# A change to a kernel

A Trainium2 kernel in Tile. Each change is traced through the code before it is run; then its result is given, and at the end why.

## The inputs

The reference program's inputs, by name, type and shape:

~~~text
x: float32 [8, 256, 512]
fside_S2_0: float32 [256]
ctx_2048: float32 [8, 256, 512]
mask_BxSx4224_bf0: bool [8, 256, 1056]
L0_attn_Wq: float32 [512, 512]
L0_attn_Wk: float32 [128, 512]
L0_attn_Wv: float32 [128, 512]
L0_attn_Wo: float32 [512, 512]
L0_attn_lambda_q1: float32 [16]
L0_attn_lambda_k1: float32 [16]
L0_attn_lambda_q2: float32 [16]
L0_attn_lambda_k2: float32 [16]
L0_attn_ln_w: float32 [32]
L0_xattn_k: float32 [32, 512]
L0_ffn_gate_up_proj: float32 [8, 704, 512]
L0_ffn_down_proj: float32 [8, 512, 352]
L0_ffn_router_w: float32 [8, 512]
L1_attn_w_qkv: float32 [1536, 512]
L1_attn_w_o: float32 [512, 512]
L1_xattn_wq: float32 [512, 512]
L1_xattn_wk: float32 [512, 512]
L1_xattn_wv: float32 [512, 512]
L1_xattn_wo: float32 [512, 512]
L1_ffn_W_gate: float32 [16, 512]
L1_ffn_W_qkv: float32 [1536, 512]
~~~

## The kernel

This version passes the check below. Parts that the changes do not touch are left out, as marked.

~~~python
import math
from bisect import insort
from contextlib import ExitStack
import concourse.bass as bass
import concourse.tile as tile
from concourse import mybir
from concourse._compat import with_exitstack
from concourse.masks import make_identity
F32 = mybir.dt.float32
BF16 = mybir.dt.bfloat16
AF = mybir.ActivationFunctionType
ALU = mybir.AluOpType
AX = mybir.AxisListType
PSUM = bass.MemoryType.PSUM
P = 128
B, S, D = 8, 256, 512
NT = B * S // P
TPG = 4
NG = NT // TPG
GT = TPG * P
KB = D // P
# ... lines 22 to 27 left out
NH = S // NHEAD
# ... lines 29 to 31 left out
NB = 2 * B * S // P + E - 1
NS = 2 * B * S // P + E // 2
ROWS = B * S + P
# ... lines 35 to 37 left out
def decoder_kernel(ctx: ExitStack, tc: tile.TileContext, a: dict, out: bass.AP):
# ... lines 39 to 43 left out
    small = ctx.enter_context(tc.tile_pool(name="small", bufs=4))
# ... lines 45 to 69 left out
    ctx_d = dram.tile([P, KB, B * S], F32, tag="ctx_d", name="ctx_d")
# ... lines 71 to 77 left out
    def toeplitz(h):
        flat = filters[h].rearrange("m c -> (m c)")[KPAD - D :]
        return flat.rearrange("(m c) -> m c", c=KPAD - 1)[:, :D]
    flip = [0]
    def evacuate(dst, src):
        flip[0] ^= 1
        if flip[0]:
            nc.scalar.copy(dst, src)
        else:
            nc.vector.tensor_copy(dst, src)
    def wait_for(ins, name, reason):
        tc.add_manual_dep(
            ins,
            name,
            mybir.DependencyInfo(mybir.DependencyClass.Sync, mybir.DependencyReason.DATA),
            reason=reason,
        )
    def load_w(slot, at, src, cols, behind=None):
        view = slot[:, at : at + KB * cols].rearrange("p (k c) -> p k c", k=KB)
        ins = nc.sync.dma_start(out=view, in_=src.rearrange("(k p) c -> p k c", p=P))
        if behind:
            wait_for(ins.ins, behind, "not among the tokens' transfers")
        return view
    def rsqrt(dst, src, scale):
        n = dst.shape[-1]
        nc.gpsimd.tensor_scalar(dst, src, scale, EPS, ALU.mult, ALU.add)
        nc.gpsimd.tensor_tensor(dst, dst, neg_half[:, :n], ALU.pow)
    def moments(mv, src):
        st = small.tile([P, 6], F32, tag="bn_st", name="bn_st")
        nc.vector.bn_stats(out=st, in_=src)
        nc.vector.bn_aggr(out=mv, in_=st)
    def norm_later(dst, src, later=lambda f: f()):
        mv = small.tile([P, 2], F32, tag="bn_mv", name="bn_mv")
        moments(mv, src)
        rstd = small.tile([P, 1], F32, tag="rstd", name="rstd")
        later(lambda: rsqrt(rstd, mv[:, 1:2], 1.0))
        return lambda: nc.vector.tensor_scalar(
            dst, src, mv[:, 0:1], rstd, ALU.subtract, ALU.mult
        )
    def layernorm(dst, src):
        norm_later(dst, src)()
    def transpose(psum, dst, src, tag="tr"):
        pt = psum.tile([P, KB, P], F32, tag=tag, name="pt")
        for k in range(KB):
            nc.tensor.transpose(pt[:, k, :], src[:, k * P : (k + 1) * P], ident)
        evacuate(dst, pt)
    def project(ps, lhsT, rhs, n=KB):
        for k in range(n):
            nc.tensor.matmul(ps, lhsT=lhsT(k), rhs=rhs(k), start=(k == 0), stop=(k == n - 1))
    def columns_by_block(ps, dst, w, n, rhs):
        for k in range(KB):
            nc.tensor.matmul(
                ps[32 * k : 32 * k + 32, :],
                lhsT=w[:, n * k : n * k + 32],
                rhs=rhs(k),
                start=True,
                stop=True,
            )
        nc.scalar.copy(dst, ps)
    def sum_of_blocks(dst, pt, parts):
        for i in range(pt.shape[1]):
            nc.tensor.transpose(pt[:, i, :], parts[:, i * P : (i + 1) * P], ident)
        n = dst.shape[2]
        nc.vector.tensor_reduce(
            dst, pt.rearrange("p t (k r n) -> p t r n k", k=KB, n=n)[:, :, 0], AX.X, ALU.add
        )
    MM, TR = 0.86, 0.45
    def product_steps(tile, lhsT, rhs, done, cost=MM):
        ps = []
        def step(k):
            if k == 0:
                ps.append(tile())
            nc.tensor.matmul(
                ps[0], lhsT=lhsT(k), rhs=rhs(k), start=(k == 0), stop=(k == KB - 1)
            )
            if k == KB - 1:
                done(ps[0])
        return [(cost, lambda k=k: step(k)) for k in range(KB)]
    def turned(pools, dst, src, tag="mm"):
        pt = pools.tile([P, KB, P], F32, tag=tag, name="pt")
        for k in range(KB):
            nc.tensor.transpose(pt[:, k, :], src[:, k * P : (k + 1) * P], ident)
        nc.scalar.copy(dst, pt)
    def turned_group(work, pools, g):
        xT = []
        def step(ti):
            if ti == 0:
                xT.append(work.tile([P, KB, GT], F32, tag="xT", name="xT", bufs=1))
            turned(pools, xT[0][:, :, ti * P : (ti + 1) * P], x[g * TPG + ti])
        return xT, [(0, [(TR, lambda ti=ti: step(ti))]) for ti in range(TPG)]
    def add_norm_later(work, t, ps, at):
        r = work.tile([P, D], F32, tag="row", name="res", bufs=3)
        nc.vector.tensor_tensor(r, ps, x[t], ALU.add)
        at(1, "mid", norm_later(x[t], r, lambda f: at(0, "end", f)))
    class Pipeline:
        def __init__(self):
            self.steps = []
        def push(self, *stages):
            self.steps.append(list(stages))
            for step in reversed(self.steps):
                step.pop(0)()
            self.steps = [step for step in self.steps if step]
        def flush(self):
            while self.steps:
                for step in reversed(self.steps):
                    step.pop(0)()
                self.steps = [step for step in self.steps if step]
    def diff_attention():
        st0 = ctx.enter_context(ExitStack())
        wpool = st0.enter_context(tc.tile_pool(name="w_diff", bufs=1))
        w = wpool.tile([P, 7168], F32, tag="w", name="w_l0")
        wk = load_w(w, 2048, a["L0_attn_Wk"], P)
        wq_in = load_w(w, 0, a["L0_attn_Wq"], D)
        load_x(range(2, TPG))
        wv = load_w(w, 2560, a["L0_attn_Wv"], P)
        wo = w[:, 3072:5120].rearrange("p (k c) -> p k c", k=KB)
        for t in range(4):
            nc.sync.dma_start(
                out=wo[32 * t : 32 * t + 32],
                in_=a["L0_attn_Wo"][P * t : P * (t + 1), :].rearrange("(k d) c -> d k c", d=32),
            )
        lnw = const.tile([P, 1], F32, tag="lnw", name="lnw")
        for i in range(4):
            nc.sync.dma_start(out=lnw[32 * i : 32 * (i + 1), :], in_=a["L0_attn_ln_w"].unsqueeze(1))
        lv = const.tile([P, 4, HD0], F32, tag="lv", name="lv")
        for i, n in enumerate(("q1", "k1", "q2", "k2")):
            nc.sync.dma_start(
                out=lv[:, i, :],
                in_=a[f"L0_attn_lambda_{n}"].unsqueeze(0).broadcast_to([P, HD0]),
            )
        load_x(range(TPG, NT))
        spread_filters()
        wq = w[:, 5120:7168].rearrange("p (k c) -> p k c", k=KB)
        for i in range(KB):
            dst = wq[:, :, i * P : (i + 1) * P].rearrange("p k (n d) -> p k n d", d=HD0)
            src = wq_in.rearrange("p k (n i d) -> p k i n d", i=4, d=HD0)[:, :, i]
            for k in range(KB):
                if i % 2:
                    nc.vector.tensor_copy(dst[:, k], src[:, k])
                else:
                    nc.gpsimd.tensor_copy(dst[:, k], src[:, k])
        half = const.tile([P, 2], F32, tag="half", name="half")
        for i in range(2):
            nc.vector.tensor_reduce(
                half[:, i : i + 1],
                ident.rearrange("p (s i d) -> p s i d", i=2, d=HD0)[:, :, i, :],
                AX.XY,
                ALU.add,
            )
        quad = const.tile([P, 4], F32, tag="quad", name="quad")
        nc.vector.tensor_reduce(quad, ident.rearrange("p (t d) -> p t d", t=4), AX.X, ALU.add)
        nc.vector.tensor_scalar(
            wo, wo, lnw, 1.0 - LAMBDA_INIT, ALU.mult, ALU.mult
        )
        lam = const.tile([P, 4], F32, tag="lam", name="lam")
        lp = const.tile([P, 2, HD0], F32, tag="lp", name="lp")
        for i in range(2):
            nc.vector.tensor_tensor(lp[:, i, :], lv[:, 2 * i, :], lv[:, 2 * i + 1, :], ALU.mult)
        nc.vector.tensor_reduce(lam[:, 0:2], lp, AX.X, ALU.add)
        nc.scalar.activation(lam[:, 0:2], lam[:, 0:2], AF.Exp)
        nc.vector.tensor_tensor(lam[:, 2:3], lam[:, 1:2], lam[:, 0:1], ALU.subtract)
        nlam = const.tile([P, 1], F32, tag="nlam", name="nlam")
        nc.vector.tensor_scalar(nlam, lam[:, 2:3], LAMBDA_INIT, None, ALU.subtract)
        clear_slots(wpool)
        def prepare(work, pools, g, at, here):
            qT = work.tile([P, KB, GT], F32, tag="qT", name="qT")
            kz = work.tile([P, 2, GT], F32, tag="kz", name="kz")
            v = work.tile([P, TPG, P], F32, tag="v", name="v", bufs=3)
            xT, turns = turned_group(work, pools, g)
            batches = [slice(b * S, (b + 1) * S) for b in range(2)]
            def values(ti, ps=[]):
                if ti == 0:
                    ps.append(pools.tile([P, TPG, P], F32, tag="mm", name="ps_v"))
                project(
                    ps[-1][:, ti, :],
                    lambda k: xT[0][:, k, ti * P : (ti + 1) * P],
                    lambda k: wv[:, k, :],
                )
                if ti == TPG - 1:
                    nc.scalar.copy(v, ps.pop())
            values_steps = [(MM, lambda ti=ti: values(ti)) for ti in range(TPG)]
            def keys(tokens):
                def done(ps):
                    for i in range(2):
                        nc.scalar.mul(kz[:, i, tokens], ps, half[:, i : i + 1])
                n = tokens.stop - tokens.start
                return product_steps(
                    lambda: pools.tile([P, n], F32, tag="mm", name="ps_k"),
                    lambda k: wk[:, k, :],
                    lambda k: xT[0][:, k, tokens],
# ... lines 268 to 270 left out
            if g:
                need = turns + [(0, values_steps), (0, keys(slice(0, GT)))]
            else:
                need = turns[:2] + [(0, keys(batches[0]))]
                need += [(3, steps) for _, steps in turns[2:]]
                need += [(8, keys(batches[1])), (9, values_steps)]
            for b, tokens in enumerate(batches):
                for c, first in enumerate((0, 1, 4, 5)):
                    block = feature_block(pools, qT, xT, wq, 0, c, HD0**-0.5, tokens)
                    need.append((8 * b + first, block))
            need.sort(key=lambda piece: piece[0])
            if g == NG - 1:
                for t in range(2):
                    load_context(work, t)
                for t in range(NT):
                    slot = 16 * g + 6 + t
                    at(slot - here, "fill", [(TR, lambda t=t: turn_context(work, pools, t))])
            return (
                need,
                lambda rows, c, at, n: qT[rows, c // 4 * 2 + c % 2, at : at + n],
                lambda rows, c, at, n: kz[rows, c // 2 % 2, at : at + n],
# ... lines 292 to 297 left out
        def turn_context(work, pools, t):
            c = work.tile([P, KB, P], F32, tag="cT", name="cT")
            turned(pools, c, cx.pop(t))
# ... lines 301 to 303 left out
        def gather(work, pools, at, yT, n, c, o, r):
# ... lines 305 to 309 left out
            d = work.tile([P, S], F32, tag="second", name="second")
# ... lines 311 to 315 left out
            def sums():
                ps = pools.tile([P, 2, 4], F32, tag="mm", name="ps_ss")
# ... lines 318 to 328 left out
                at(1, "fill", [(TR / 2, lambda: scale(wide))])
            def scale(wide):
                pt = pools.tile([P, 2, P], F32, tag="mm", name="pt_rr")
# ... lines 332 to 336 left out
                if k == 1:
                    last.extend(out_tile(work, pools, 2 * n + i, yT, at) for i in range(2))
                    for steps in last:
                        at(0, "fill", steps[: KB - 1])
                elif k == KB - 1:
                    for steps in last:
                        at(0, "fill", steps[KB - 1 :])
# ... lines 344 to 346 left out
        def squares(n):
            n = n % 2 * KB * S
            return w[:, n : n + KB * S].rearrange("p (k s) -> p k s", k=KB)
        def out_tile(work, pools, t, yT, at):
            return out_block(pools, yT, t % 2, wo, lambda ps: add_norm_later(work, t, ps, at))
        def finish(work, pools, t0, yT, at):
            cost = 2 * (0.4 + TR + KB * MM)
# ... lines 354 to 362 left out
            means = work.tile([P, S], F32, tag="means", name="means", bufs=1)
            def sums():
                ps = pools.tile([P, S], F32, tag="mm", name="ps_ss")
# ... lines 366 to 376 left out
                pt = pools.tile([P, 2, P], F32, tag="mm", name="pt_ss")
# ... lines 378 to 386 left out
            def roots(i, rr):
# ... lines 388 to 396 left out
                at(apart + 1, "fill", [(TR, lambda: scaled(i))])
            def scaled(i):
                pt = pools.tile([P, KB, P], F32, tag="mm", name="pt_rr")
# ... lines 400 to 413 left out
    def long_conv(router, load_experts, xh, ch, ps_t, meanwhile):
        skip = a["fside_S2_0"]
        with ExitStack() as st:
# ... lines 417 to 420 left out
            sk = work.tile([P, S], F32, tag="skip", name="skip", bufs=1)
            nc.sync.dma_start(out=sk, in_=skip.unsqueeze(0).broadcast_to([P, S]))
            tokens = ctx_d.rearrange("p k (b i s) -> p k b i s", b=B, i=2)
            for i in range(2):
                for k in range(KB):
                    nc.sync.dma_start(out=ch[i][:, k], in_=tokens[:, k, :, i, :])
# ... lines 427 to 500 left out
        at = pool.tile([P, m], F32, tag="fm_at", name="fm_at")
# ... lines 502 to 528 left out
    def experts(rt):
# ... lines 530 to 540 left out
        def load_gu_last(pieces):
            k = KB - 1
            gu[k] = [p[:, : E * FF].rearrange("p (e c) -> p e c", c=FF) for p in pieces]
# ... lines 544 to 553 left out
        before = rt.tile([P, P], F32, tag="before", name="before")
# ... lines 555 to 558 left out
        slots = rt.tile([P, 2, NT], mybir.dt.int32, tag="slots", name="slots")
# ... lines 560 to 574 left out
        def router(work, rows_late):
# ... lines 576 to 598 left out
            def route(ps_t, xv, half):
                tiles = list(range(half, NT, 2))
# ... lines 601 to 621 left out
                def logits():
                    pt = ps_t.tile([P, PH // 2, P], F32, tag="tr", name="pt_r")
                    i, rows = part.pop()
                    sum_of_blocks(raw[:, i : i + PH // 2, :], pt, rows)
                def token_tile(i, pool):
# ... lines 627 to 636 left out
                    xn.append(r)
# ... lines 638 to 642 left out
                    if (i + 1) % (PH // 2) == 0:
                        j = i + 1 - PH // 2
                        rows = pool.tile([P, D], F32, tag="rpart", name="rpart", bufs=1)
                        columns_by_block(
                            ps_t.tile([P, D], F32, tag="tr", name="ps_r"),
                            rows,
# ... lines 649 to 652 left out
                        part.append((j, rows))
# ... lines 654 to 676 left out
                def send():
# ... lines 678 to 690 left out
                    for i, t in enumerate(tiles):
                        for j in range(2):
# ... lines 693 to 703 left out
                            if half == 0:
                                sent.append(ins.ins.name)
# ... lines 706 to 717 left out
        def block_table(ps_t, counts, half):
# ... lines 719 to 725 left out
            for row, step in ((full, P), (blk, 1)):
                nc.gpsimd.iota(
                    row,
                    pattern=[[step, row.shape[-1]]],
# ... lines 730 to 800 left out
        def blocks(ps_t, buffers, late_tokens, meanwhile):
            with ExitStack() as st:
# ... lines 803 to 807 left out
                def load(b):
# ... lines 809 to 826 left out
                    if half == 0:
                        tc.declare_no_dep(
                            ins.ins,
                            group="dispatch1",
                            reason="all slots of these blocks are of tokens of the first half",
                        )
                        for name in sent:
                            wait_for(ins.ins, name, "the tokens of the first half")
# ... lines 835 to 838 left out
                for i, (f0, m) in enumerate(FCH):
# ... lines 840 to 844 left out
                    dn.append(d)
                xT = {}
                def turn(b):
                    xT[b] = work.tile([P, KB, P], F32, tag="xT", name="xT_b")
                    if b < NE:
                        turned(ps_t, xT[b], xb[b][2], "tr")
                    else:
                        transpose(ps_t, xT[b], xb[b][2])
                def gate_up(b, between=lambda: None):
                    e, row, _ = xb.pop(b)
                    x_b = xT.pop(b)
# ... lines 856 to 869 left out
                    behind.append((b, e, row, h))
                def turn_hidden():
# ... lines 872 to 880 left out
                    turned_h.append((b, e, row, hT))
                def down():
                    b, e, row, hT = turned_h.pop(0)
                    po = psum.tile([P, D], F32, tag="o", name="po_m")
                    for i, (_, m) in enumerate(FCH):
# ... lines 886 to 947 left out
                assert NB - NS <= len(buffers)
# ... lines 949 to 961 left out
        def combine(t, buffers):
# ... lines 963 to 965 left out
            def load():
                ins = nc.sync.dma_start(out=x[t], in_=xd[t])
                if t > 1:
                    wait_for(ins.ins, arrived[t - 2], "the rows of an earlier tile")
# ... lines 970 to 976 left out
                arrived.append(ins.ins.name)
            def add(later=lambda f: f()):
# ... lines 979 to 982 left out
                norm.append(norm_later(x[t], x[t], later))
            return load, add, lambda: norm[0]()
        return clear_slots, load_experts, load_gu_last, router, blocks, combine, wide
    def causal_attention(name, prepare, finish, upb=KB, gather=None):
# ... lines 987 to 992 left out
        with ExitStack() as st:
# ... lines 994 to 999 left out
            for i in range(2):
                neg.append(work.tile([P, 3, 4, upb], F32, tag=f"neg{i}", name="neg", bufs=1))
                n = work.tile([P, 2, 4, 32], BF16, tag=f"terms{i}", name="terms", bufs=1)
                nc.vector.memset(n, 0.0)
                terms.append(n)
# ... lines 1005 to 1012 left out
            def maxima(u):
                g, b, c = unit(u)
                q, k, _ = groups[g]
                ps = ps_sc.tile([P, 4, D], F32, tag="sc", name="ps_q")
                block = ps[:, :, : 3 * P].rearrange("p s (j k) -> p s j k", j=3)
                for j, (i, keys) in enumerate(((0, 0), (1, 1), (1, 0))):
                    for s in range(4):
                        rows = slice(32 * s, 32 * s + 32)
                        nc.tensor.matmul(
                            block[:, s, j, :],
                            lhsT=q(rows, c, b * S + i * P, P),
                            rhs=k(rows, c, b * S + keys * P, P),
# ... lines 1025 to 1027 left out
                d = work.tile([P, 3, 4, P], F32, tag="rows", name="rows", bufs=1 if name == "s" else 2)
                nc.scalar.copy(d.rearrange("p j s k -> p s j k"), block)
                rows = d[:, 0:2].rearrange("p j s k -> p (j s) k")
                nc.gpsimd.affine_select(
                    out=rows,
                    in_=rows,
# ... lines 1034 to 1053 left out
            def turn(n):
                ps = pools.tile([P, 2, P], F32, tag="mm", name="ps_n")
# ... lines 1056 to 1064 left out
                negT[n] = work.tile([P, S], BF16, tag="negT", name="negT")
                nc.scalar.copy(negT[n], ps.rearrange("p i c -> p (i c)"))
            def weights(u):
                g, b, c = unit(u)
                q, k, _ = groups[g]
                ps = ps_sc.tile([P, 4, D], F32, tag="sc", name="ps_k")
                block = ps[:, :, : 3 * P].rearrange("p s (j q) -> p s j q", j=3)
                for j in range(2):
                    at = 1 if j else slice(0, 3, 2)
                    for s in range(4):
                        rows = slice(32 * s, 32 * s + 32)
                        nc.tensor.matmul(
                            block[:, s, at, :],
                            lhsT=k(rows, c, b * S + j * P, P),
                            rhs=q(rows, c, b * S + j * P, P * (2 - j)),
# ... lines 1080 to 1082 left out
                    for s in range(4):
                        rows = slice(32 * s, 32 * s + 32)
                        nc.tensor.matmul(
                            block[:, s, at, :],
                            lhsT=take[rows, c : c + 1].broadcast_to([32, P]),
                            rhs=negT[u // upb][rows, j * P :],
# ... lines 1089 to 1094 left out
                    out=p[:, 0:2].rearrange("p j s q -> p (j s) q"),
                    in_=p[:, 0:2].rearrange("p j s q -> p (j s) q"),
                    compare_op=ALU.is_ge,
                    fill=0.0,
                    base=0,
                    pattern=[[0, 8], [1, P]],
                    channel_multiplier=-1,
                )
                if u < units - upb:
                    nc.gpsimd.tensor_tensor(p[:, 3], p[:, 1], p[:, 2], ALU.add)
            def products(u):
                g, b, c = unit(u)
                v = groups[g][2]
                p = pT.pop(u)
                late = u >= units - upb
                spare = late and u % 2
                ps = (pools if spare else ps_pv).tile(
                    [P, 2, S], F32, tag="mm" if spare else "pv", name="ps_pv"
                )
                for j in range(2):
                    for s in range(4):
                        nc.tensor.matmul(
                            ps[32 * s : 32 * s + 32, 0, j * P :],
                            lhsT=v(2 * b + j, 4 * c + s),
                            rhs=p[:, 1, s, :] if j else p[:, 0:3:2, s, :],
                            start=(j == 0),
                            stop=(j == 1),
                        )
                first = p[:, 0:3:2] if late else p[:, 0:4:3]
                for j in range(2 if late else 1):
                    for s in range(4):
                        nc.tensor.matmul(
                            ps[32 * s : 32 * s + 32, 1, j * P :],
                            lhsT=ones_v,
                            rhs=p[:, 1, s, :] if j else first[:, :, s, :],
                            start=(j == 0),
                            stop=(j == 1 or not late),
                        )
                r = work.tile([P, S], F32, tag="rsum", name="rsum")
                nc.vector.reciprocal(r, ps[:, 1, :])
                if c == 0:
                    yT[u // upb] = work.tile([P, KB, S], F32, tag="yT", name="yT_b")
                if gather:
                    gather(work, pools, at, yT[u // upb], u // upb, c, ps[:, 0, :], r)
                else:
                    nc.vector.tensor_tensor(yT[u // upb][:, c, :], ps[:, 0, :], r, ALU.mult)
            upg = 2 * upb
            units = upg * NG
            wait = upb + 1
            lag = wait + 1
            now = [0]
            events = {}
            queue, after, current = [], [], []
            due = [0]
            def at(slots, place, f):
                if place == "due mid":
                    at(slots, "mid", lambda: insort(queue, f, key=lambda piece: piece[0]))
                elif place == "fill":
                    after.append((now[0] + slots, f))
                    after.sort(key=lambda piece: piece[0])
                else:
                    events.setdefault((now[0] + slots, place), []).append(f)
            def happen(place):
                for f in events.pop((now[0], place), []):
                    f()
            def fill(budget):
                while budget > 0.3:
                    if not current:
                        if after and after[0][0] <= now[0]:
                            due[0] = units + 99
                            current.extend(after.pop(0)[1])
                        elif queue:
                            due[0], steps = queue.pop(0)
                            current.extend(steps)
                        else:
                            return 0.0
                    c, f = current.pop(0)
                    f()
                    budget -= c
                return budget
# ... lines 1175 to 1181 stand in the diff
                    while current:
                        c, f = current.pop(0)
                        f()
                        spent += c
                    if queue and queue[0][0] <= slot:
                        due[0], steps = queue.pop(0)
                        current.extend(steps)
                return spent
            def pressure(u):
                total = most = 0.0
                begun = [(due[0], current)] if current and due[0] < units + 99 else []
                for slot, steps in begun + queue:
                    total += sum(c for c, _ in steps)
                    most = max(most, total / max(1, slot - u))
                return most
            def sums(u):
                nonlocal per_batch
                if lag <= u < units + lag:
                    products(u - lag)
                    if (u - lag) % upb == upb - 1:
                        n = (u - lag) // upb
                        per_batch = finish(work, pools, 2 * n, yT.pop(n), at)
            begin(0)
            need(0)
            per_batch = 0.0
            left = 0.0
            for u in range(units + lag + 2):
                now[0] = u
                happen("start")
                rate = max(2.4, pressure(u) + per_batch / upb)
                if u < units:
                    largest = maxima(u)
                    short = max(0.0, min(0.8, rate - 1.8))
                    if rate > 2.7:
                        short += (rate - 2.7) / 2
                    left = fill(left + short)
                    sums(u)
                    happen("mid")
                    if u >= wait:
                        weights(u - wait)
                    if u % upg == upb and u // upg + 1 < NG:
                        begin(u // upg + 1)
                    left = fill(left + rate - short - MM) - need(u + 1)
                    if u and u % upb == 0:
                        turn(u // upb - 1)
                    left = fill(left + MM)
                    largest()
                    if u % upb == upb - 1:
                        split(u // upb)
                else:
                    if u < units + wait:
                        weights(u - wait)
                    sums(u)
                    happen("mid")
                    left = fill(left + rate) - need(u + 1)
                    if u == units:
                        turn(B - 1)
                happen("end")
            while after or current or events:
                now[0] += 1
                happen("start")
                happen("mid")
                fill(9.0)
                happen("end")
    def feature_block(pools, r, xT, w, at, c, scale=1.0, tokens=slice(0, GT)):
        cs = slice(at + c * P, at + (c + 1) * P)
        n = tokens.stop - tokens.start
        return product_steps(
            lambda: pools.tile([P, n], F32, tag="mm", name="ps_f"),
            lambda k: w[:, k, cs],
            lambda k: xT[0][:, k, tokens],
            lambda ps: nc.scalar.mul(r[:, c, tokens], ps, scale),
            MM * n / GT,
        )
    def token_block(pools, xT, w, at, ti, done):
        return product_steps(
            lambda: pools.tile([P, D], F32, tag="mm", name="ps_t"),
            lambda k: xT[0][:, k, ti * P : (ti + 1) * P],
            lambda k: w[:, k, at : at + D],
            done,
        )
    def out_block(pools, yT, i, w, done):
        return product_steps(
            lambda: pools.tile([P, D], F32, tag="mm", name="ps_o"),
            lambda k: yT[:, k, i * P : (i + 1) * P],
            lambda k: w[:, k, :],
            done,
        )
    def self_weights(w, behind):
        return load_w(w, 0, a["L1_attn_w_qkv"], 3 * D, behind), load_w(
            w, 3 * D * KB, a["L1_attn_w_o"], D, behind
        )
    def self_attention(wqkv, wo, arrive):
        with tc.manual_schedule(engines={mybir.EngineType.DVE, mybir.EngineType.Pool}):
            first = [arrive(t) for t in range(2)]
            for load, _, _ in first:
                load()
            roots = []
            for _, add, _ in first:
                add(roots.append)
            for root, (_, _, norm) in zip(roots, first):
                root()
                norm()
        def prepare(work, pools, g, at, here):
            qT = work.tile([P, KB, GT], F32, tag="qT", name="qT")
            kT = work.tile([P, KB, GT], F32, tag="kT", name="kT")
            v = work.tile([P, TPG, D], F32, tag="v", name="v_s")
            xT, turns = turned_group(work, pools, g)
            def arriving(t, slot, place):
                load, add, norm = arrive(t)
                at(slot - here, place, load)
                at(slot - here + 1, "mid", lambda: add(lambda f: at(0, "end", f)))
                at(slot - here + 2, "mid", norm)
            def value(ti, slot):
                return slot, token_block(
                    pools, xT, wqkv, 2 * D, ti, lambda ps: nc.scalar.copy(v[:, ti, :], ps)
                )
            hold = {(0, 1): 2, (1, 0): 5, (1, 1): 6}
# ... lines 1300 to 1306 stand in the diff
                        (slot, feature_block(pools, qT, xT, wqkv, 0, c, HD1**-0.5, tokens))
                    )
                    pieces.append((slot, feature_block(pools, kT, xT, wqkv, D, c, 1.0, tokens)))
                late = 9 if g == NG - 1 else 7
                for ti in range(2 * b, 2 * b + 2):
                    pieces.append(value(ti, late if b else 5))
                pieces.sort(key=lambda piece: piece[0])
                if g == 0 and b == 1:
                    for t in range(2, TPG):
                        arriving(t, 0, ("start", "end")[t % 2])
                if (g, b) in hold:
                    for slot, steps in pieces:
                        at(hold[g, b] - here, "due mid", (2 * KB * g + slot, steps))
                else:
                    need += pieces
            need.sort(key=lambda piece: piece[0])
            if g + 1 < NG:
                for ti in range(TPG):
                    arriving((g + 1) * TPG + ti, 1 + ti if g == 0 else 2 * KB * g - 1 + ti, "end")
            return (
                need,
                lambda rows, c, at, n: qT[rows, c, at : at + n],
                lambda rows, c, at, n: kT[rows, c, at : at + n],
                lambda k, h: v[:, k, 32 * h : 32 * h + 32],
            )
        def finish(work, pools, t0, yT, at):
            for i in range(2):
                done = lambda ps, t=t0 + i: add_norm_later(work, t, ps, at)
                at(1, "fill", out_block(pools, yT, i, wo, done))
            return 2 * KB * MM
        causal_attention("s", prepare, finish)
    def cross_weights(w):
        return [
            load_w(w, i * D * KB, a[f"L1_xattn_{n}"], D)
            for i, n in enumerate(("wq", "wk", "wv", "wo"))
        ]
    def quadrants(m):
        return [[m[:, 2 * j : 2 * j + 2, i * S : (i + 1) * S] for j in range(2)] for i in range(2)]
    def seven_weights(work, w, eng):
        (a11, a12), (a21, a22) = quadrants(w)
        sums = [work.tile([P, 2, S], F32, tag="ws", name="ws", bufs=9) for _ in range(3)]
        eng.tensor_tensor(sums[0], a21, a22, ALU.add)
        eng.tensor_tensor(sums[1], sums[0], a11, ALU.subtract)
        eng.tensor_tensor(sums[2], a12, sums[1], ALU.subtract)
        eng.tensor_tensor(a21, a11, a21, ALU.subtract)
        return a11, a12, sums[1], a21, a22, sums[0], sums[2]
    def seven_tokens(work, xT):
        (b11, b21), (b12, b22) = quadrants(xT)
        t = work.tile([P, 4, 2, S], F32, tag="ts", name="ts", bufs=1)
        nc.vector.tensor_tensor(t[:, 0], b12, b11, ALU.subtract)
        nc.gpsimd.tensor_tensor(t[:, 2], b22, b12, ALU.subtract)
        nc.vector.tensor_tensor(t[:, 1], b22, t[:, 0], ALU.subtract)
        nc.vector.tensor_tensor(t[:, 3], b21, t[:, 1], ALU.subtract)
        return b11, b21, t[:, 1], t[:, 2], t[:, 3], t[:, 0], b22
    def seven_products(work, pools, weights, tokens, dst, token_major=False):
        def product(n):
            ps = pools.tile([P, 2, S], F32, tag="mm", name="ps_7")
            rows, cols = (tokens, weights) if token_major else (weights, tokens)
            for i in range(2):
                project(
                    ps[:, i, :],
                    lambda k: rows[n][:, k, i * P : (i + 1) * P],
                    lambda k: cols[n][:, k, :],
                    n=2,
                )
            return ps
        def part(name):
            return work.tile([P, 2, S], F32, tag=name, name=name, bufs=1)
        p1, u2, u3 = part("p1"), part("u2"), part("u3")
        add = lambda out, ps, other: nc.vector.tensor_tensor(out, ps, other, ALU.add)
        nc.scalar.copy(p1, product(0))
        add(dst(0, 0), product(1), p1)
        add(u2, product(2), p1)
        add(u3, product(3), u2)
        add(dst(1, 0), product(4), u3)
        ps = product(5)
        add(dst(1, 1), ps, u3)
        add(u2, ps, u2)
        add(dst(0, 1), product(6), u2)
    def cross_attention(wq, wk, wv, wo):
        scale = D**-0.5
        def batch(work, pools, ps_s, n, qT, kT, v, cx, ctxT):
            q0 = n % 2 * S
            sc, sm = [], []
            def scores():
                for i in range(2):
                    ps = ps_s.tile([P, 2 * S], F32, tag="sc", name="ps_x")
                    q = lambda k: qT[:, k, q0 + i * P : q0 + (i + 1) * P]
                    project(ps[:, :S], q, lambda k: ctxT[:, k, :])
                    project(ps[:, S:], q, lambda k: kT[:, k, q0 : q0 + S])
# ... lines 1397 to 1399 left out
                    sc.append(work.tile([P, 2 * S], F32, tag="sc", name="sc_x"))
                    sm.append(small.tile([P, 1], F32, tag="xsm", name="xsm"))
                    nc.scalar.activation(sc[i], ps, AF.Exp, bias=mx, scale=scale, accum_out=sm[i])
                    nc.vector.reciprocal(sm[i], sm[i])
            def products():
                pT = work.tile([P, KB, S], F32, tag="pT", name="pT_x", bufs=1)
                for i in range(2):
                    transpose(pools, pT[:, :, i * P : (i + 1) * P], sc[i], "mm")
                yT.append(work.tile([P, KB, S], F32, tag="yT", name="yT_x", bufs=1))
                for f in range(0, KB, 2):
                    po = pools.tile([P, 2, S], F32, tag="pv", name="po_x", bufs=2)
# ... lines 1411 to 1420 left out
                    ps = pools.tile([P, D], F32, tag="mm", name="ps_o")
# ... lines 1422 to 1430 left out
        with ExitStack() as st:
# ... lines 1432 to 1438 left out
            for g in range(NG):
                ctxs = []
                for n in range(2 * g, 2 * g + 2):
                    cx = work.tile([P, 2, D], F32, tag="cx", name="cx_x")
                    nc.sync.dma_start(out=cx, in_=cin[:, 2 * n : 2 * n + 2, :])
                    ctxT = work.tile([P, KB, S], F32, tag="ctxT", name="ctxT_x")
                    nc.sync.dma_start(out=ctxT, in_=ctx_d[:, :, n * S : (n + 1) * S])
                    ctxs.append((cx, ctxT))
                xT = work.tile([P, KB, GT], F32, tag="xT", name="xT", bufs=1)
                for ti in range(TPG):
                    transpose(pools, xT[:, :, ti * P : (ti + 1) * P], x[g * TPG + ti], "mm")
                x7 = seven_tokens(work, xT)
# ... lines 1451 to 1457 left out
                v = work.tile([P, TPG, D], F32, tag="v", name="v_x", bufs=1)
# ... lines 1459 to 1468 left out
    def routed_attention(wqkv, wg):
        idx = index_row(const, H1, "idx_h")
        def prepare(work, pools, g, at, here):
            qT = work.tile([P, KB, GT], F32, tag="qT", name="qT")
            kT = work.tile([P, GT], F32, tag="kT1", name="kT1")
            v = work.tile([P, TPG, HD1], F32, tag="v1", name="v1_r")
            k4 = work.tile([P, TPG, 4, HD1], F32, tag="k4", name="k4")
            ind = work.tile([P, TPG, H1], F32, tag="ind", name="ind")
            itop = work.tile([P, TPG, H1], F32, tag="itop", name="itop")
            part = work.tile([P, GT], F32, tag="gpart", name="gpart", bufs=1)
            def gate_parts():
                columns_by_block(
                    pools.tile([P, GT], F32, tag="mm", name="ps_g"), part, wg, H1, lambda k: xT[0][:, k, :]
                )
            def gates():
                pt = pools.tile([P, TPG, P], F32, tag="mm", name="pt_g")
                gate = work.tile([P, TPG, H1], F32, tag="gate", name="gate")
                sum_of_blocks(gate, pt, part)
                softmax_small(work, gate, H1)
                top = work.tile([P, TPG], F32, tag="top", name="top")
                first_max(work, gate, H1, idx, top, ind)
                nc.vector.tensor_tensor(
                    itop, ind, top.unsqueeze(2).broadcast_to([P, TPG, H1]), ALU.mult
                )
            def chosen(dst, ps, by):
# ... lines 1494 to 1500 left out
                nc.vector.tensor_reduce(dst, sel.rearrange("p h d -> p d h"), AX.X, ALU.add)
            def key(ti, ps):
                k = k4[:, ti]
                chosen(k[:, 0, :], ps, ind[:, ti, :])
                nc.vector.tensor_copy(k[:, 1:4, :], k[:, 0:1, :].broadcast_to([P, 3, HD1]))
            def keys_turned():
                pt = pools.tile([P, TPG, P], F32, tag="mm", name="pt_k")
                for ti in range(TPG):
                    nc.tensor.transpose(
                        pt[:, ti, :], k4[:, ti].rearrange("p r d -> p (r d)"), ident
                    )
                nc.scalar.copy(kT, pt.rearrange("p t q -> p (t q)"))
            xT, need = turned_group(work, pools, g)
            need.append((0, [(MM, gate_parts)]))
            need.append((0, feature_block(pools, qT, xT, wqkv, 0, 0, HD1**-0.5)))
            need.append((0, [(TR, gates)]))
            need.append((0, feature_block(pools, qT, xT, wqkv, 0, 1, HD1**-0.5)))
            for ti in range(TPG):
                need.append(
                    (0, token_block(pools, xT, wqkv, D, ti, lambda ps, ti=ti: key(ti, ps)))
                )
            need.append((0, feature_block(pools, qT, xT, wqkv, 0, 2, HD1**-0.5)))
            need.append((0, [(TR, keys_turned)]))
            for c in range(3, KB):
                need.append((c, feature_block(pools, qT, xT, wqkv, 0, c, HD1**-0.5)))
            for ti in range(TPG):
                need.append(
                    (
                        5 + ti // 2 * (4 if g == NG - 1 else 2),
                        token_block(
                            pools, xT, wqkv, 2 * D, ti,
                            lambda ps, ti=ti: chosen(v[:, ti, :], ps, itop[:, ti, :]),
# ... lines 1533 to 1535 left out
            return (
                need,
                lambda rows, c, at, n: qT[rows, c, at : at + n],
                lambda rows, c, at, n: kT[rows, at : at + n],
                lambda k, h: v[:, k, :],
            )
        def finish(work, pools, t0, yT, at):
            def out(i):
                t = t0 + i
                ps = pools.tile([P, KB, P], F32, tag="mm", name="ps_y")
# ... lines 1546 to 1549 left out
            for i in range(2):
                at(1, "fill", [(TR, lambda i=i: out(i))])
            return 2 * TR
# ... lines 1553 to 1633 left out
def kernel(**inputs):
# ... lines 1635 to 1648 left out
    out = nc.dram_tensor("out_0", (B, S, D), F32, kind="ExternalOutput").ap()
# ... lines 1650 to 1653 left out
~~~

## The check

Each version is built for the chip and then run in the instruction-level simulator with its race detector on. The run must end, and the outputs must be finite and agree with the reference within bounds. A version can fail by a data race, a semaphore race, a deadlock, NaN or inf, wrong values, a read of memory that it has not written, or a refusal by the build. The simulator fills memory that was never written with NaN and refuses most reads of bytes that still belong to an earlier tile. Tile gives a tile its slot at its first write; tiles of one tag take their slots in the order in which the code first writes them, while other ready work may be reordered; a deadlock over slots is found when the kernel is built.

## Change 1, to the kernel above

~~~diff
--- before.py
+++ after.py
@@ -1175,7 +1175,7 @@
             def begin(g):
                 pieces, *groups[g] = prepare(work, pools, g, at, now[0])
                 queue.extend((upg * g + slot, steps) for slot, steps in pieces)
-                assert queue == sorted(queue, key=lambda piece: piece[0])
+                queue.sort(key=lambda piece: piece[0])
             def need(slot):
                 spent = 0.0
                 while (current and due[0] <= slot) or (queue and queue[0][0] <= slot):
@@ -1300,7 +1300,7 @@
             need = []
             for b in range(2):
                 tokens = slice(b * S, (b + 1) * S)
-                pieces = [(b * KB - 1, steps) for _, steps in turns[2 * b : 2 * b + 2]]
+                pieces = [(b * KB - (2 if g else 1), steps) for _, steps in turns[2 * b : 2 * b + 2]]
                 for c in range(KB):
                     slot = b * KB + c
                     pieces.append(
~~~

### Trace

1. Hunk 1, in `begin(g)`: the assertion that `queue` is already ordered becomes a stable sort by slot. It touches only the Python list, and it serves all attentions that go through `causal_attention`. Hunk 2, in `self_attention`'s `prepare`: the turn pieces of groups g ≥ 1 move from slots -1 and 3 to -2 and 2. Buffers behind them: `xT` (tag "xT", `bufs=1`), PSUM tag "mm", and reads of `x[...]`.

2. Numbers: NT=16, NG=4, upb=4, upg=8, units=32. `begin` runs for g=0 before the loop, then at u=4, 12 and 20. Global turn slots are -1 and 3 for g=0, then 6 and 10, 14 and 18, 22 and 26. Group g-1 ends with the feature blocks of c=3 and two value blocks, all at slot 8g-1 (7, 15, 23).

3. Does the order invert? Formerly turns at 8g-1 were placed after equal keys, since `insort` goes to the right and the old queue came first. Now 8g-2 sorts ahead of any piece of slot 8g-1 still queued. For g=1, `hold[1, 0]` is 5, so insertion happens at u=5, "mid". Half (0,1) enters at u=2. Its slot-7 work is 2×1.72 + 2×3.44 = 10.3. At u=3 some 27.5 units of cost are due by slot 7, a rate of about 6.9. About 11.2 remain at u=5 "mid", so the slot-7 pieces are still queued. The next `fill` then emits the group-1 turns first. The inversion is real.

4. Do the late blocks read the wrong `xT`? Each `turned_group` call has its own list `xT = []`, and the closures keep the old tile through `xT[0]`. The values remain group 0's.

5. Can the new `xT` overwrite the old one? With `bufs=1` the new tile gets its slot at its first write, `nc.scalar.copy(dst, pt)`, only after the release that depends on every accessor of the old tile. Those accessors include the slot-7 matmuls written later in the code. No race follows, but the two copies must wait for later code.

6. Is that a cycle? The two turns of ti=0 and ti=1 each hold one "mm" bank: `pt` is [P,4,128] F32, 2 KiB. Group 0's slot-7 blocks each need an "mm" bank too. With two "mm" buffers the cycle closes; with three, one is left. The buffer counts are in the omitted lines 994 to 999. PSUM has 8 banks; "sc" is [P,4,512] F32, 4 banks, and "pv" [P,2,256] takes one, so "mm" can have up to three. `spare = late and u % 2` sends alternate late products from `ps_pv` to `pools`, which suits one "pv" bank and three "mm" banks but does not prove it.

7. With three banks, run it: `pt` 0 and `pt` 1 wait. The feature q block takes the third bank, its `nc.scalar.mul` drains it, then feature k, then the values of ti=2 and ti=3 in turn. None reads the new `xT`. The scheduler may emit that ready ACT work before the blocked copies. After the last value matmul the old `xT` is released and the copies proceed.

8. Middle trip: `begin(2)` at u=12 places turns at 14, before the slot-15 pieces. `finish` at u=13 adds out blocks at u=14, which may take "mm" between them. They read `yT` and `wo`, and their DVE add drains the bank without the new `xT`. Last trip: slots 22 and 23 are alike. Turns ti=2 and ti=3 at 8g+2 follow all slot-(8g-1) work, so only two banks are ever blocked.

9. Are the `x` tiles ready? Group 1: normalisation is emitted at u=3, 4, 5 and 6 "mid". Turns 0 and 1 enter at u=5; 2 and 3 enter at u=6 "mid", and the next `fill` follows that event. Group 2: loads at 7 to 10, norms at 9 to 12 "mid", before `begin(2)`, which follows "mid" of u=12. Group 3: norms at 17 to 20, `begin(3)` later at u=20. Each turn is written after its normalisation.

10. Other users of the sort: it is stable, so queues already in order, which the old assertion required of diff and routed attention, are unchanged.

11. Weighing: the riskiest place is the new `xT` copy standing before the old tile's last readers with `bufs=1`. Deadlock at build follows if "mm" has two buffers; with three, the remaining bank lets the readers finish and step 5's release orders the copy. The deciding count is not printed. The bank arithmetic and the `spare` line lean towards three, so a pass is forecast, with a slot deadlock as the main risk.

Verdict before the run: it passes the check (chance of passing: 54 in 100).

### Result

The version deadlocked.

~~~text
DeadlockException: Deadlock detected!
Tile xT_9405 (needed by I-9411, InstTensorCopy from kernel.py::160) is waiting for a slot of tag 'xT' (without tag= or offset=, a tile's tag is its name) of pool 's_work' (bufs=1); all of that tag's slots are held by xT_9029.
Tile ps_f_9424 (needed by I-9425, InstMatmult from kernel.py::150) is waiting for a slot of tag 'mm' of pool 's_ps' (bufs=3); all of that tag's slots are held by ps_f_9418, pt_9406, pt_9412.
If the tiles on a line above must be live at the same time, raise bufs= for their tag or give some of them another tag.
  line 1650, in kernel: with tile.TileContext(nc) as tc:
~~~

## Trying a fix

The message has `xT_9405` waiting for the single slot held by `xT_9029`, while `ps_f_9424` waits for "mm" (`bufs=3`), held by `pt_9406`, `pt_9412` and `ps_f_9418`. The new `8g-2` slot emits two turns before the old group's c=3 feature and late value blocks at `8g-1`. Those blocks read the old `xT`, so both turn copies wait for them. Step 7 lets the third bank drain; the message shows it still held. Its drain, `nc.scalar.mul`, likely stands behind the blocked copies on ScalarE, an order that rests on left-out lines. A repair can write every old reader before the new turns. Moving those blocks to slot 6 of their group does so for every group and keeps the earlier turns; a second `xT` slot would need 8 KiB more per partition.

~~~diff
--- before.py
+++ after.py
@@ -1303,10 +1303,10 @@
                 pieces = [(b * KB - (2 if g else 1), steps) for _, steps in turns[2 * b : 2 * b + 2]]
                 for c in range(KB):
-                    slot = b * KB + c
+                    slot = min(b * KB + c, 2 * KB - 2)
                     pieces.append(
                         (slot, feature_block(pools, qT, xT, wqkv, 0, c, HD1**-0.5, tokens))
                     )
                     pieces.append((slot, feature_block(pools, kT, xT, wqkv, D, c, 1.0, tokens)))
-                late = 9 if g == NG - 1 else 7
+                late = 9 if g == NG - 1 else 2 * KB - 2
                 for ti in range(2 * b, 2 * b + 2):
                     pieces.append(value(ti, late if b else 5))
~~~

The old blocks and the next turns now share key `8g-2`. The stable sort and `insort` keep the older entries first, so all readers of the old `xT` precede the new copies. No tile or byte is added. The blocks' own turns still come earlier, at slot 3 or 2. The risk is the higher pressure, which moves "mm" work among scores and products and could expose another ordering fault; a pass is likelier. Chance of passing: 80 in 100.

The patched version passed the check.

The run confirms that the patched order passes the check; it was not run on a chip. The patch cures the fault: `8g-2` and the single `xT` slot stay. It gives up one slot of deadline for the moved blocks, the last group's c=3 blocks too, though no group follows. Neither edit was tested alone. The printed code writes the third bank's drain after the blocked copies; that ScalarE kept this order is inferred from the held slot, since the lines that set up the pools and the scheduling are left out.

## Why change 1 failed

The message names two waits that close a circle: the new `xT` waits for the old tile's last readers, and one of those readers waits for an "mm" slot, two of which are held by tiles that only the blocked copies drain. A wait for a slot is a deadlock when every holder's release stands behind that wait. Before the change the turns had key `8g-1`, equal to that of the old group's last blocks. `insort` and `queue.extend` put equal keys behind those already queued, so the readers of the old `xT` were written first. The patch restores that order with both at `8g-2`.

On a chip. The build stops while the instructions are being ordered, so no program exists and nothing reaches a chip.

The trace in hindsight. Step 7 went wrong. It granted three "mm" slots, as the message confirms, and then assumed that `nc.scalar.mul` would drain the third: "The scheduler may emit that ready ACT work before the blocked copies". Reordering was taken for granted. The printed code puts both `nc.scalar.copy(dst, pt)` of the turns before that mul, on the same engine, and both copies need a slot that only the later blocks can release. Counting what each blocked copy holds, and on which engine the drain stands, would have shown that all three slots could fill with nothing certain to empty one.

Step 11 repeated this by making the verdict hang on two slots or three, although step 6's bank arithmetic already allowed at most three. Step 8's conclusion, "so only two banks are ever blocked", is false for the same reason: the message shows the third "mm" slot held as well, by ps_f_9418. Steps 3, 5 and 6 had found the inversion, the `bufs=1` wait and the two held banks. The patched version passes with the inversion removed and the slot counts unchanged, which agrees with them.

To carry over. When a change moves the first write of a tile whose tag has no free slot ahead of the old tile's last readers, list the slots that the blocked writes hold. Then check that the readers can all finish with the slots left, counting a reader's slot as held for as long as its drain may stand behind a blocked write on the same engine. Do not rely on reordering that is only permitted.
